# Two transformer layers with multi-head attention and expert feed-forward stages

A Trainium2 kernel in raw Bass, and a series of changes to it. Each change is traced through the code, then its result is given.

Five engine programs run side by side in one block and are ordered only by explicit semaphores. In each layer, attention goes through sixteen halves, each a group of four heads by 512 queries. `s_plan` lays out score units (`"S"`), maximum combines (`"K"`) and maximum rows (`"M"`), and PE passes the `"S"` and `"M"` entries through a ring of four PSUM banks between the steps of the current half. Pool splits the maxima into three parts, DVE copies them to `mrow`, and sync loads them into `Qs` with four DMAs per half on `m_ld`, which PE awaits before the half's steps. The output in bank 7 goes to `Osb`, its sums are inverted by DVE and broadcast by sync into `RB`, and Pool multiplies the two.

## The inputs

The reference program's inputs, by name, type and shape:

~~~text
L0_attn_x: float32 [2, 1024, 128]
L0_attn_Wq: float32 [128, 128]
L0_attn_bq: float32 [128]
L0_attn_Wk: float32 [128, 128]
L0_attn_bk: float32 [128]
L0_attn_Wv: float32 [128, 128]
L0_attn_bv: float32 [128]
L0_attn_Wp: float32 [128, 128]
L0_attn_bp: float32 [128]
L0_attn_bias_table: float32 [249, 16]
L0_attn_temperature: float32 [1]
L0_ffn_router_w: float32 [8, 128]
L0_ffn_expert_bias: float32 [8]
L0_ffn_w1: float32 [8, 256, 128]
L0_ffn_w3: float32 [8, 256, 128]
L0_ffn_w2: float32 [8, 128, 256]
L0_ffn_sw1: float32 [2, 256, 128]
L0_ffn_sw3: float32 [2, 256, 128]
L0_ffn_sw2: float32 [2, 128, 256]
L1_attn_W_Q: float32 [128, 128]
L1_attn_W_K: float32 [128, 128]
L1_attn_W_V: float32 [128, 128]
L1_attn_W_O: float32 [128, 128]
L1_ffn_ln1_w: float32 [128]
L1_ffn_ln1_b: float32 [128]
L1_ffn_ln2_w: float32 [128]
L1_ffn_ln2_b: float32 [128]
L1_ffn_smha_sim: float32 [128, 8]
L1_ffn_smha_gates: float32 [8]
L1_ffn_q_proj: float32 [8, 128, 128]
L1_ffn_k_proj: float32 [8, 128, 128]
L1_ffn_v_proj: float32 [8, 128, 128]
L1_ffn_o_proj: float32 [8, 128, 128]
L1_ffn_moe_sim: float32 [128, 8]
L1_ffn_moe_gates: float32 [8]
L1_ffn_w1: float32 [8, 128, 128]
L1_ffn_w2: float32 [8, 128, 128]
~~~

## The kernel

This version passes the check below. Parts that the changes do not touch are left out, as marked.

~~~python
import math
from contextlib import ExitStack
import concourse.bass as bass
from concourse import mybir
F32 = mybir.dt.float32
BF16 = mybir.dt.bfloat16
F32R = mybir.dt.float32r
ALU = mybir.AluOpType
ACT = mybir.ActivationFunctionType
AX = mybir.AxisListType
P = 128
C = 128
BATCH, SEQ = 2, 1024
TOK = BATCH * SEQ
NT = TOK // P
NC = TOK // 512
HEADS, HD = 16, 8
HG = 4
NG = HEADS // HG
GROUPS = BATCH * NG
KT = SEQ // P
PARTS = 3
PAIRS = HG // 2
HALVES = 2 * GROUPS
ROWS = 6 * HD
TROWS = ROWS + PARTS
Q_ROWS = ((0, 0, 3), (1, 3, 2), (2, 5, 1))
K_ROWS = ((0, 3), (3, 2), (5, 1))
RING = 4
EXP = 8
FFN_SEQ = EXP + 2
REL = 249
DREV = 384
NEG = -1.0e30
LN_EPS = 1e-5
class Chain:
    def __init__(self, eng, sem):
        self.eng, self.sem, self.n, self.term = eng, sem, 0, 0
    def link(self, ins):
        self.n += 1
        ins.then_inc(self.sem, 1)
        self.eng.wait_ge(self.sem, self.term + self.n)
    def enter(self, it, per):
        self.start, self.per, self.term = self.n, per, it * per
    def leave(self, iters):
        assert self.n - self.start == self.per, (self.n - self.start, self.per)
        self.n, self.term = self.start + self.per * iters, 0
def t_steps(layer, H):
    h = H % 2
    if layer == 0:
        return [(kt, 0) for kt in range(KT)]
    return [(kt, max(0, kt - 4 * h) * P) for kt in range(4 * h + 4)]
def s_units(layer, H):
    h = H % 2
    out = []
    for q in ((2, 3, 0, 1) if h == 0 else (4, 5, 6, 7)):
        width = SEQ if layer == 0 else (q + 1) * P
        for kh in range(2):
            w = min(512, width - 512 * kh)
            if w > 0:
                out += [("S", H, 2 * pr + hh, q, kh, w) for pr in range(PAIRS) for hh in range(2)]
    return out
LAG = (1, 2)
LEAD = (8, 8)
COMBINE_AFTER, MAX_AFTER = 1, 5
def s_stream(layer):
    stream, late, ends = [], [], []
    for H in range(HALVES):
        for n, what in enumerate(s_units(layer, H)):
            stream.append(what)
            late = [(name, K, k - 1) for name, K, k in late]
            stream += [(name, K) for name, K, k in late if k == 0]
            late = [x for x in late if x[2] > 0]
        ends.append(len(stream))
        late += [("K", H, COMBINE_AFTER), ("M", H, MAX_AFTER)]
    return stream + [(name, K) for name, K, k in late], ends
def two_halves(layer, H):
    return layer == 0 or H % 2 == 1
def cost(what):
    return what[5] + 60 if what[0] == "S" else 200
def s_plan(layer):
    stream, ends = s_stream(layer)
    marks = [ends[H + LAG[layer] - 1] + LEAD[layer] if H + LAG[layer] < HALVES else len(stream) for H in range(HALVES)]
    plan = []
    for H in range(HALVES):
        part = stream[marks[H]:marks[H + 1] if H + 1 < HALVES else len(stream)]
        steps = t_steps(layer, H)
        t_total, total = sum(512 - off for _, off in steps), sum(cost(x) for x in part)
        here, done, i, t_done = [[] for _ in steps], 0, 0, 512 - steps[0][1]
        for what in part:
            while i < len(steps) - 1 and done * t_total >= total * t_done:
                i += 1
                t_done += 512 - steps[i][1]
            here[i].append(what)
            done += cost(what)
        if layer == 1 and H == HALVES - 1:
            here[5].append(("C",))
        plan.append(here)
    return stream[:marks[0]], plan
def ring_of(layer):
    first, plan = s_plan(layer)
    place, n = {}, 0
    for what in first + [w for H in plan for step in H for w in step]:
        if what[0] != "K":
            place[what] = n
            n += 1
    return place, n
def block_net(nc, a, out):
    ctx = ExitStack()
    with ctx:
        def sb(name, shape, dt=F32):
            return ctx.enter_context(nc.sbuf_tensor(name, shape, dt))
        def sem(name):
            return ctx.enter_context(nc.semaphore(name))
        def dram(name, shape, dt):
            return nc.dram_tensor(name, shape, dt).ap()
# ... lines 117 to 121 left out
        PS = ctx.enter_context(nc.psum_tensor("PS", [P, 8 * 512], F32))
        def bank(n, lo=0, hi=512):
            return PS[:, n * 512 + lo:n * 512 + hi]
# ... lines 125 to 156 left out
        with ExitStack() as over:
            def part(name, kib, dt=F32R):
                return over.enter_context(nc.sbuf_tensor(name, [P, kib * 256], dt))
# ... lines 160 to 173 left out
        def at(kib, size):
            return arena[:, kib * 256:(kib + size) * 256]
        def bf(kib, size):
            return at(kib, size).bitcast(BF16)
# ... lines 178 to 182 left out
        V = at(64, 8).rearrange("p (g k c) -> p g k c", g=GROUPS, k=KT)
# ... lines 184 to 187 left out
        OT = at(100, 32).rearrange("p (g q) -> p g q", g=GROUPS)
# ... lines 189 to 198 left out
        RB = [fw[:, 0:1024].rearrange("p (s q) -> p s q", s=2), at(136, 4).rearrange("p (s q) -> p s q", s=2)]
        def gate_bufs(n):
            tmp = gate1_tmp if n == 1 else gate_tmp
            return [tmp[:, k * 128:(k + 1) * 128].rearrange("p (t e) -> p t e", e=EXP) for k in range(4)] + [
                tmp[:, 512:640].rearrange("p (e t) -> p e t", e=EXP)]
# ... lines 204 to 227 left out
        PT = at(80, 16).rearrange("p (k q) -> p k q", k=KT)
# ... lines 229 to 258 left out
        xhi_made, xlo_made, whi_made, wlo_made, ghi_made, glo_made = (sem(n) for n in (
            "xhi_made", "xlo_made", "whi_made", "wlo_made", "ghi_made", "glo_made"))
        att = [{n: sem(f"{n}{l}") for n in (
            "ld0", "ld1", "ld2", "ld3", "m_ld",
            "ring_full", "ring_free", "st_ps", "e_done", "av_done", "o_ev", "mx_ready", "mp_ready", "v_staged",
            "sum_in", "sum_inv", "sum_out", "rb_in", "r_done", "pj_ps", "pj_ev")}
            for l in range(2)]
        h_ld = [sem(f"h_ld{s}") for s in range(2)]
# ... lines 267 to 275 left out
        FIRST_LOADS, LATE_LOADS = 8, 20
        first_units, unit_plan, place, n_units = [], [], [], []
        for l in range(2):
            first_part, planned = s_plan(l)
            first_units.append(first_part)
            unit_plan.append(planned)
            where, count = ring_of(l)
            place.append(where)
            n_units.append(count)
        def steps_before(l, H):
            return sum(len(t_steps(l, K)) for K in range(H))
        def last_s(l, H):
            return max(place[l][w] for w in s_units(l, H)) + 1
        def two_before(l, H):
            return sum(1 for K in range(H + 1) if two_halves(l, K))
        def sum_step(l, H):
            return (4 if l == 0 else 3) if H % 2 == 0 or l == 0 else 4
        def ffn_experts(eng, expert, chain=None, per=0):
            expert(0, 0, 0, 0, 0)
            expert(1, 0, 8, 1, 1)
            with eng.Fori(0, 3) as it:
                if chain:
                    chain.enter(it, per)
                expert(it * 2 + 2, it * 16, 16, 0, 2)
                expert(it * 2 + 3, it * 16, 24, 1, 2)
            if chain:
                chain.leave(3)
            expert(8, 0, 64, 0, 2)
            expert(9, 0, 72, 1, 3)
        block = ctx.enter_context(nc.Block())
        @block.sync
        def _(sp):
# ... lines 308 to 310 left out
            first = [(dst[:, 0, :], a[name]) for dst, name in ((wq, "L0_attn_Wq"), (wk, "L0_attn_Wk"), (wv, "L0_attn_Wv"))]
            first += [(cols[:, k:k + 1], a[name].rearrange("(p a) -> p a", a=1)) for k, name in enumerate(("L0_attn_bq", "L0_attn_bk"))]
            first += [(temp, a["L0_attn_temperature"].partition_broadcast(P)), (bvb[:, :], a["L0_attn_bv"].partition_broadcast(P)),
                      (erow[:, 0, :], a["L0_ffn_expert_bias"].partition_broadcast(P))]
            assert len(first) == FIRST_LOADS
            for dst, src in first:
                sp.dma_start(dst, src).then_inc(w_in, 16)
# ... lines 318 to 320 left out
            for s in range(2):
                sp.dma_start(fw0[:, s, 0:768], a["ffn_w"][s]).then_inc(f_w[s], 16)
            late = [(router[:, k, 0:EXP], a[name]) for k, name in ((1, "L1_ffn_smha_sim"), (2, "L1_ffn_moe_sim"))]
            late += [(erow[:, k, :], a[name].partition_broadcast(P)) for k, name in ((1, "L1_ffn_smha_gates"), (2, "L1_ffn_moe_gates"))]
            late += [(cols[:, k:k + 1], a[name].rearrange("(p a) -> p a", a=1)) for k, name in enumerate((
# ... lines 326 to 333 left out
            def store_qk(l, b):
                sp.wait_ge(split_done, 4 * l + 2 * b + 1)
                for part, row, times in Q_ROWS:
                    src = qsp[:, part, b * SEQ:(b + 1) * SEQ]
                    for n in range(times):
                        dst = bass.AP(tensor=q_dram[l].tensor, offset=(b * HEADS * ROWS + (row + n) * HD) * SEQ,
                                      ap=[[ROWS * SEQ, HEADS], [SEQ, HD], [1, SEQ]])
                        sp.dma_start(dst, src).then_inc(qk_stored[l][b], 16)
                sp.wait_ge(split_done, 4 * l + 2 * b + 2)
                for row, parts in K_ROWS:
                    for n in range(parts):
                        dst = bass.AP(tensor=k_dram[l].tensor, offset=(b * HEADS * TROWS + (row + n) * HD) * SEQ,
                                      ap=[[TROWS * SEQ, HEADS], [SEQ, HD], [1, SEQ]])
                        sp.dma_start(dst, ksp[:, n, b * SEQ:(b + 1) * SEQ]).then_inc(qk_stored[l][b], 16)
            def load_stacks(l, n):
                for hh in range(2):
                    for dr, rows, at_ in ((q_dram[l], ROWS, q_at), (k_dram[l], TROWS, k_at)):
                        src = bass.AP(tensor=dr.tensor, offset=(2 * n * HG + hh) * rows * SEQ,
                                      ap=[[SEQ, rows], [2 * rows * SEQ, 2 * PAIRS], [1, SEQ]])
                        dst = bf(at_[2 * n], 8)[64 * hh:64 * hh + rows, :].rearrange("p (r t) -> p r t", r=2 * PAIRS)
                        sp.dma_start(dst, src).then_inc(att[l][f"ld{n}"], 16)
            def load_bias(G):
                parity = G % 2
                for j in range(HG):
                    src = bass.AP(tensor=drev_dram.tensor, offset=G * (HG * PARTS * DREV) + j * PARTS * DREV,
                                  ap=[[1, P], [DREV, PARTS], [1, 256]])
                    sp.dma_start(Hst[:, parity, j, :, :], src).then_inc(h_ld[parity], 16)
            def max_rows(l, H):
                A, G, h = att[l], H // 2, H % 2
                sp.wait_ge(A["ring_free"], place[l]["M", H] + 1)
                if H:
                    sp.wait_ge(A["m_ld"], 64 * H)
                for j in range(HG):
                    row, first = 64 * (j % 2) + ROWS, 12 * (PAIRS * (j % 2) + j // 2)
                    dst = Qs[G][row:row + PARTS, j // 2, 512 * h:512 * (h + 1)].rearrange("p (q t) -> p q t", t=P)
                    sp.dma_start(dst, mrow[first:first + 12, H % 2, :]).then_inc(A["m_ld"], 16)
            def sums_out(l, H):
                sp.wait_ge(att[l]["o_ev"], H + 1)
                sp.dma_start(sums[:, H % 2, :], Osb[HD:P:32, H % 2, :].rearrange("j (c e) -> j c e", e=16))\
                    .then_inc(att[l]["sum_in"], 16)
            def sums_back(l, H):
                A = att[l]
                sp.wait_ge(A["sum_inv"], H + 1)
                sp.dma_start(sum_dram[l][H].rearrange("j (c e) -> (j c) e", e=16), rsums[:, H % 2, :]).then_inc(A["sum_out"], 16)
                sp.wait_ge(A["sum_out"], 16 * (H + 1))
                if H >= 1:
                    sp.wait_ge(A["r_done"], H)
                src = bass.AP(tensor=sum_dram[l].tensor, offset=H * HG * 512, ap=[[512, HG], [0, 32], [1, 512]])
                sp.dma_start(RB[l][:, H % 2, :], src).then_inc(A["rb_in"], 16)
            def attention_feed(l, between=None):
                A = att[l]
                for H in range(LAG[l]):
                    max_rows(l, H)
                for H in range(HALVES):
                    if H >= 1:
                        sums_out(l, H - 1)
                    if l == 0 and H % 2 == 1 and H // 2 + 2 < GROUPS:
                        sp.wait_ge(A["st_ps"], HG * steps_before(l, H))
                        load_bias(H // 2 + 2)
                    if H >= 1:
                        sums_back(l, H - 1)
                    if H + LAG[l] < HALVES:
                        max_rows(l, H + LAG[l])
                    if between and H == HALVES - 1:
                        between()
                sums_out(l, HALVES - 1)
                sums_back(l, HALVES - 1)
            sp.wait_ge(ones_set, 1)
            for l in range(2):
                dst = bass.AP(tensor=k_dram[l].tensor, offset=ROWS * SEQ, ap=[[TROWS * SEQ, GROUPS * HG], [SEQ, PARTS], [1, SEQ]])
                sp.dma_start(dst, ones_rows).then_inc(ones_stored, 16)
            for b in range(BATCH):
                store_qk(0, b)
            sp.wait_ge(drev_ready, 1)
            for part in range(PARTS):
                for b in range(BATCH):
                    dst = drev_dram[b * NG:(b + 1) * NG, :, part, :].rearrange("g j n -> (g j) n")
                    sp.dma_start(dst, dpart[:, part, :]).then_inc(drev_stored, 16)
            sp.wait_ge(cb_ev, 1)
            sp.dma_start(comb_dram[0], combT[:, :]).then_inc(comb_stored, 16)
            sp.wait_ge(comb_stored, 16)
            for b in range(BATCH):
                sp.wait_ge(qk_stored[0][b], 16 * 12)
            sp.wait_ge(ones_stored, 16 * 2)
            comb_rows = comb_dram[0].rearrange("(e t) k -> e (t k)", e=EXP)
            def load_gate(e, slot):
                sp.dma_start(cwb[:, slot, :], comb_rows[e].partition_broadcast(P)).then_inc(f_c[slot], 16)
            load_gate(0, 1)
            def next_expert(n, slot, routed, first=False):
                sp.wait_ge(wlo_made, n + 1)
                sp.dma_start(fw0[:, slot, 0:768], a["ffn_w"][n + 2]).then_inc(f_w[slot], 16)
                if routed:
                    if not first:
                        sp.wait_ge(gw_made, n * 8)
                    load_gate(n + 1, slot)
            next_expert(0, 0, True, True)
            next_expert(1, 1, True)
            with sp.Fori(0, 2) as it:
                next_expert(it * 2 + 2, 0, True)
                next_expert(it * 2 + 3, 1, True)
            next_expert(6, 0, True)
            next_expert(7, 1, False)
            load_stacks(0, 0)
            load_stacks(0, 2)
            sp.wait_ge(drev_stored, 16 * PARTS * BATCH)
            sp.wait_ge(y_done, 8 * FFN_SEQ)
            load_bias(0)
            load_stacks(0, 1)
            load_bias(1)
            load_stacks(0, 3)
            attention_feed(0)
            sp.wait_ge(att[0]["r_done"], HALVES)
            sp.wait_ge(y_ev, NC)
            for n_, name in enumerate(("q_proj", "k_proj", "v_proj", "o_proj", "w1", "w2")):
                sp.dma_start(fw[:, n_ * 1024:(n_ + 1) * 1024].rearrange("p (e c) -> p e c", e=EXP),
                             a["L1_ffn_" + name].rearrange("e c h -> c e h")).then_inc(fw_in, 16)
            store_qk(1, 0)
            sp.wait_ge(qk_stored[1][0], 16 * 12)
            load_stacks(1, 0)
            load_stacks(1, 1)
            store_qk(1, 1)
            sp.wait_ge(z_ready, 12)
            sp.wait_ge(qk_stored[1][1], 16 * 12)
            load_stacks(1, 2)
            load_stacks(1, 3)
            rows = [comb_dram[n].rearrange("(e t) k -> e (t k)", e=EXP) for n in (1, 2)]
            def load_rw(n, *experts):
                for e in experts:
                    sp.dma_start(rwb[e], rows[n][e].partition_broadcast(P)).then_inc(rw_in[e], 16)
            def load_first_rw():
                sp.wait_ge(att[1]["ring_free"], place[1]["C",] + 1)
                sp.dma_start(comb_dram[1], combT[:, :]).then_inc(comb_stored, 16)
                sp.wait_ge(comb_stored, 32)
                sp.wait_ge(att[1]["st_ps"], HG * steps_before(1, 12))
                load_rw(0, 0, 1, 2, 3, 4, 5)
            attention_feed(1, load_first_rw)
            sp.wait_ge(att[1]["st_ps"], HG * steps_before(1, HALVES))
            load_rw(0, 6, 7)
            sp.wait_ge(cb_ev, 2)
            sp.dma_start(comb_dram[2], combT[:, :]).then_inc(comb_stored, 16)
            sp.wait_ge(comb_stored, 48)
            load_rw(1, *range(EXP))
            o_v = out.rearrange("b (t p) c -> p (b t) c", p=P)
            for c in range(NC):
                sp.wait_ge(fin_ev, c + 1)
                sp.dma_start(o_v[:, 4 * c:4 * c + 4, :], otok[:, 4 * c:4 * c + 4, :]).then_inc(stored, 16)
            sp.wait_ge(stored, 16 * NC)
        @block.gpsimd
        def _(pool):
            own = Chain(pool, pool_own)
            g = nc.gpsimd
# ... lines 485 to 510 left out
            def attention(l):
                A = att[l]
                pool.wait_ge(v_ev, 4 * (l + 1))
                def stage(G):
                    if G >= 2:
                        pool.wait_ge(A["av_done"], steps_before(l, 2 * (G - 1)))
                    src = V[:, G, :, :].rearrange("p k (j c) -> p k j c", j=HG)
                    g.tensor_copy(Vst[:, G % 2, :, :, 0:HD], src).then_inc(A["v_staged"], 1)
                def max_parts(H):
                    par = H % 2
                    if two_halves(l, H):
                        pool.wait_ge(A["mx_ready"], two_before(l, H))
                        src = mneg[:, par, :]
                    else:
                        pool.wait_ge(A["ring_free"], last_s(l, H))
                        src = mx[:, par, 0, :]
                    part = [mparts[:, par, :].rearrange("p (h a c) -> p h a c", h=HG, a=PARTS)[:, :, a, :] for a in range(PARTS)]
                    src = src.rearrange("p (h c) -> p h c", h=HG)
                    rest = mrest[:, par, :].rearrange("p (h c) -> p h c", h=HG)
                    own.link(g.tensor_copy(part[0], src))
                    own.link(g.tensor_tensor(rest, src, part[0], ALU.subtract))
                    own.link(g.tensor_copy(part[1], rest))
                    g.tensor_tensor(part[2], rest, part[1], ALU.subtract).then_inc(A["mp_ready"], 1)
                def normalise(H):
                    G, h = H // 2, H % 2
                    pool.wait_ge(A["rb_in"], 16 * (H + 1))
                    g.tensor_tensor(OT[:, G, 512 * h:512 * (h + 1)], Osb[:, h, :], RB[l][:, h, :], ALU.mult).then_inc(A["r_done"], 1)
                stage(0)
                for H in range(LAG[l]):
                    max_parts(H)
                for H in range(HALVES):
                    if H % 2 == 0 and H // 2 + 1 < GROUPS:
                        stage(H // 2 + 1)
                    if H + LAG[l] < HALVES:
                        max_parts(H + LAG[l])
                    if H >= 1:
                        normalise(H - 1)
                normalise(HALVES - 1)
            pool.wait_ge(const_done, 1)
            g.memset(ones_rows, 1.0).then_inc(ones_set, 1)
            pool.wait_ge(ones_set, 1)
            own.link(g.memset(Vst[:, :, :, :, :], 0.0))
            own.link(g.memset(Vst[:, :, :, :, HD:HD + 1], 1.0))
            for c in range(NC):
                part = slice(512 * c, 512 * (c + 1))
                pool.wait_ge(xhi_made, c + 1)
                g.tensor_tensor(x_r[1][:, part], xnT[:, part], x_r[0][:, part], ALU.subtract).then_inc(xlo_made, 1)
            def gate_units(n, n_term, base, slot, kind):
                if kind in (0, 3):
                    return
                pool.wait_ge(f_c[slot], (n_term + base - (8 if slot else 16)) + 16)
                for u in range(8):
                    pool.wait_ge(g_made, n_term + base + u + 1)
                    g_ = fg[:, u % 4, :]
                    g.tensor_tensor(g_, g_, cwb[:, slot, 512 * (u // 2):512 * (u // 2 + 1)], ALU.mult).then_inc(gw_made, 1)
            ffn_experts(pool, gate_units)
            attention(0)
            attention(1)
            pool.wait_ge(fw_in, 16 * 6)
            pool.wait_ge(lg_ps, 2)
            for n in range(3):
                w = fw[:, n * 1024:(n + 1) * 1024].rearrange("p (e c) -> p e c", e=EXP)
                own.link(g.tensor_copy(w_e_hi[n], w))
                g.tensor_tensor(w_e_lo[n], w, w_e_hi[n], ALU.subtract).then_inc(ew_split, 1)
# ... lines 575 to 583 left out
        def _(act):
            s = nc.scalar
            def copies(first, dst, count_from):
                for c in range(NC):
                    act.wait_ge(tr_ps, count_from + c + 1)
                    s.activation(dst(c), bank(first + c), ACT.Copy).then_inc(tr_ev, 1)
            def split_hi(l, b):
                part = slice(b * SEQ, (b + 1) * SEQ)
                for n, (src, dst) in enumerate(((q32, qsp), (k32, ksp))):
                    act.wait_ge(q_ev if n == 0 else k_ev, 4 * l + 2 * b + 2)
                    s.activation(dst[:, 0, part], src[:, part], ACT.Copy).then_inc(hi_done, 1)
                for n, (src, dst) in enumerate(((q32, qsp), (k32, ksp))):
                    act.wait_ge(rest_done, 4 * l + 2 * b + n + 1)
                    s.activation(dst[:, 1, part], src[:, part], ACT.Copy).then_inc(mid_done, 1)
            def rows_out(n, b_rows):
                act.wait_ge(rows_ps, n + 1)
                s.activation(lrow, bank(b_rows), ACT.Copy).then_inc(rows_ev, 1)
            def gate_exps(n):
                act.wait_ge(gx_ready, n)
                gated = gate_bufs(n - 1)[3]
                s.activation(gated[:, :, :], gated[:, :, :], ACT.Exp).then_inc(ge_ready, 1)
            def attention(l):
                A = att[l]
                def evac(H):
                    act.wait_ge(A["av_done"], steps_before(l, H + 1))
                    if H >= 2:
                        act.wait_ge(A["r_done"], H - 1)
                    s.activation(Osb[:, H % 2, :], bank(7), ACT.Copy).then_inc(A["o_ev"], 1)
                m = 0
# ... lines 613 to 627 left out
            def root_var(n):
                act.wait_ge(var_ready, n)
                s.activation(small[:, 2, :], small[:, 1, :], ACT.Sqrt).then_inc(rstd_ready, 1)
            def root_squares(n):
                act.wait_ge(ss_ready, n)
                s.activation(gl[:, n, 128:152], gl[:, n, 128:152], ACT.Sqrt).then_inc(norm_ready, 1)
# ... lines 634 to 652 left out
            def g_hi(base, u, gated):
                U = base + u
# ... lines 655 to 658 left out
                if not (isinstance(U, int) and U < 4):
                    act.wait_ge(y_done, U - 3)
                s.activation(g_r[0][:, u % 4, :], fg[:, u % 4, :], ACT.Copy).then_inc(ghi_made, 1)
            def silu_units(n, n_term, base, slot, kind):
                start = n_term + base
                for u in range(8):
# ... lines 665 to 672 left out
                    if u == 4 and not (isinstance(n, int) and n == FFN_SEQ - 1):
                        act.wait_ge(f_w[1 - slot], (start + 8 - (8 if slot == 0 else 0)) + 16)
                        if not (isinstance(start, int) and start == 0):
                            act.wait_ge(y_done, start)
                        s.activation(w_r[:, 1 - slot, 0, :], fw0[:, 1 - slot, 0:768], ACT.Copy).then_inc(whi_made, 1)
            act.wait_ge(cb_ev, 1)
            for b in range(BATCH):
                act.wait_ge(qk_stored[0][b], 16 * 12)
            ffn_experts(act, silu_units)
            for u in (6, 7):
                g_hi(72, u, False)
            act.wait_ge(y_done, 8 * FFN_SEQ)
            for c in range(NC):
                s.activation(n1T[:, 512 * c:512 * (c + 1)], bank(4 + c), ACT.Silu).then_inc(y_ev, 1)
            attention(0)
            copies(4, lambda c: xtok[:, 4 * c:4 * c + 4, :].rearrange("p t c -> p (t c)"), 8)
# ... lines 689 to 704 left out
            for c in range(NC):
                act.wait_ge(att[1]["pj_ps"], c + 1)
                if c == 0:
                    act.wait_ge(att[1]["v_staged"], GROUPS)
                s.activation(sT1[:, 512 * c:512 * (c + 1)], bank(c), ACT.Copy).then_inc(att[1]["pj_ev"], 1)
            with act.Fori(0, BATCH) as b:
                for e in range(EXP):
# ... lines 712 to 749 left out
                def expert_hi(u):
                    act.wait_ge(i_g, b * 16 + u + 1)
                    if u >= 4:
                        act.wait_ge(i_used, b * 16 + u - 3)
                    s.activation(gg_r[0][:, u % 4, :], gg[:, u % 4, :], ACT.Copy).then_inc(mhi_made, 1)
# ... lines 755 to 767 left out
        def _(dve):
            own = Chain(dve, dve_own)
            v = nc.vector
            mean, var, rs, dd = small[:, 0, :], small[:, 1, :], small[:, 2, :], small[:, 3, :]
            def layer_norm(n, src, dst, ready=None):
                for t in range(NT):
                    if ready and t % 4 == 0:
# ... lines 775 to 782 left out
                own.link(v.scalar_tensor_tensor(var, var, 1.0 / C, dd, ALU.mult, ALU.add))
                v.tensor_scalar(var, var, LN_EPS, None, ALU.add).then_inc(var_ready, 1)
                dve.wait_ge(rstd_ready, n)
                own.link(v.reciprocal(rs, rs))
                for t in range(NT):
                    ins = v.tensor_scalar(dst[:, t, :], src[:, t, :], mean[:, t:t + 1], rs[:, t:t + 1], ALU.subtract, ALU.mult)
                    if t % 4 == 3:
                        ins.then_inc(z_ready, 1)
            def split_rest(l, b):
                part = slice(b * SEQ, (b + 1) * SEQ)
# ... lines 793 to 798 left out
            def per_token(x):
                return x.unsqueeze(2).to_broadcast([P, NT, EXP])
            def per_expert(x):
                return x.unsqueeze(1).to_broadcast([P, NT, EXP])
            def gate_choice(n):
                lg, top2, act_mask, gated, _ = gate_bufs(n)
                def top(dst, src):
                    own.link(v.reduce_max(small[:, 7, :], src[:, :, :], axis=AX.X))
                    own.link(v.tensor_tensor(dst[:, :, :], src[:, :, :], per_token(small[:, 7, :]), ALU.is_equal))
                    own.link(v.tensor_tensor(dst[:, :, :], dst[:, :, :], per_expert(prefer[:, :]), ALU.mult))
                    own.link(v.reduce_max(small[:, 6, :], dst[:, :, :], axis=AX.X))
                    own.link(v.tensor_tensor(dst[:, :, :], dst[:, :, :], per_token(small[:, 6, :]), ALU.is_equal))
# ... lines 811 to 834 left out
            def gate_out(n):
                dve.wait_ge(cb_ps, 1 if n == 0 else 2)
                v.tensor_copy(combT[:, :], bank((1, None, 5)[n], 0, P)).then_inc(cb_ev, 1)
            def gate(n):
                gate_choice(n)
                gate_weights(n)
                gate_out(n)
            def by_tile(x):
                return x.rearrange("p (c k e) -> p c k e", c=NC, e=EXP)
            def logits_of(n):
                return bank(n).rearrange("p (k c e) -> p c k e", k=4, c=NC)
            def gate_raw(n):
                dve.wait_ge(lg_ps, n + 1)
                v.tensor_copy(by_tile(gl[:, n, 0:128]), logits_of(6)[:, :, :, 0:EXP])
                v.tensor_copy(gl[:, n, 128:144].rearrange("p (c k) -> p c k", c=NC), logits_of(6)[:, :, :, EXP])
                v.tensor_copy(gl[:, n, 144:152], bank(5, 0, EXP)).then_inc(ss_ready, 1)
# ... lines 851 to 859 left out
            def attention(l):
                A = att[l]
                def sequence(units):
                    for what in units:
                        if what[0] == "K":
                            H = what[1]
                            par = H % 2
                            if two_halves(l, H):
                                dve.wait_ge(A["ring_free"], last_s(l, H))
                                v.tensor_tensor(mneg[:, par, :], mx[:, par, 0, :], mx[:, par, 1, :], ALU.min).then_inc(A["mx_ready"], 1)
                            continue
                        U = place[l][what]
# ... lines 872 to 876 left out
                        elif what[0] == "M":
                            H = what[1]
                            if H >= 2:
                                dve.wait_ge(A["m_ld"], 64 * (H - 1))
                            v.tensor_copy(mrow[:, H % 2, :], bank(U % RING, 0, P)[0:48, :]).then_inc(A["ring_free"], 1)
                        else:
                            v.tensor_copy(combT[:, :], bank(U % RING, 0, P)).then_inc(A["ring_free"], 1)
                def invert(H):
                    par = H % 2
                    dve.wait_ge(A["sum_in"], 16 * (H + 1))
                    if H >= 2:
                        dve.wait_ge(A["sum_out"], 16 * (H - 1))
                    v.reciprocal(rsums[:, par, :], sums[:, par, :]).then_inc(A["sum_inv"], 1)
# ... lines 890 to 901 left out
            def x_ready(c):
                dve.wait_ge(x_in[c], 16)
# ... lines 904 to 925 left out
            def weights_lo(n, slot):
                dve.wait_ge(whi_made, n + 1)
                v.tensor_tensor(w_r[:, slot, 1, :], fw0[:, slot, 0:768], w_r[:, slot, 0, :], ALU.subtract).then_inc(wlo_made, 1)
# ... lines 929 to 947 left out
            def g_lo(base, u):
                U = base + u
                dve.wait_ge(ghi_made, U + 1)
                v.tensor_tensor(g_r[1][:, u % 4, :], fg[:, u % 4, :], g_r[0][:, u % 4, :], ALU.subtract).then_inc(glo_made, 1)
# ... lines 952 to 969 left out
            for c in range(NC):
                dve.wait_ge(att[0]["pj_ps"], c + 1)
                part = slice(512 * c, 512 * (c + 1))
                dve.wait_ge(y_ev, c + 1)
                own.link(v.scalar_tensor_tensor(n1T[:, part], bank(c), bp, n1T[:, part], ALU.add, ALU.mult))
                v.tensor_tensor(xT[:, part], xT[:, part], n1T[:, part], ALU.add).then_inc(att[0]["pj_ev"], 1)
            layer_norm(2, xtok, ztok, lambda c: dve.wait_ge(tr_ev, 8 + c + 1))
            for b in range(BATCH):
                for c in (2 * b, 2 * b + 1):
                    dve.wait_ge(q_ps, 4 + c + 1)
                    v.tensor_scalar(q32[:, 512 * c:512 * (c + 1)], bank(c), 1.0 / math.sqrt(HD), None, ALU.mult).then_inc(q_ev, 1)
                split_rest(1, b)
            values(1, 0)
            dve.wait_ge(z_ready, 8)
            layer_norm(3, ztok, zz)
            gate_raw(1)
            attention(1)
            dve.wait_ge(att[1]["pj_ev"], NC)
            with dve.Fori(0, BATCH) as b:
                own.enter(b, 16)
# ... lines 990 to 1006 left out
                for i in range(KT + 2):
                    if i < KT:
                        w = (i + 1) * P
                        dve.wait_ge(s1_ps, b * KT + i + 1)
                        own.link(v.reduce_max(small[:, 3, i:i + 1], PS[:, 1024 * (i % 2):1024 * (i % 2) + w], axis=AX.X))
                        v.tensor_scalar(small[:, 4, i:i + 1], small[:, 3, i:i + 1], -1.0, None, ALU.mult).then_inc(s1_max, 1)
                    if 1 <= i <= KT:
                        q = i - 1
                        w = (q + 1) * P
                        dve.wait_ge(s1_exp, b * KT + q + 1)
                        own.link(v.reciprocal(small[:, 6, q:q + 1], small[:, 5, q:q + 1]))
                        v.tensor_scalar(P1[q % 2][:, 0:w], P1[q % 2][:, 0:w], small[:, 6, q:q + 1], None, ALU.mult).then_inc(s1_p, 1)
                    if i >= 2:
                        q = i - 2
# ... lines 1021 to 1035 left out
            own.leave(2)
            layer_norm(4, xtok, ztok, lambda c: dve.wait_ge(tr_ev, 20 + c + 1))
            gate_raw(2)
            gate_logits(2)
# ... lines 1040 to 1063 left out
        def _(pe):
            def mm(out_, lhsT, rhs, start=True, stop=True):
                return nc.tensor.matmul(out_, lhsT, rhs, start=start, stop=stop)
            def split_mm(out_, w, x, start=True, stop=True):
                mm(out_, w[0], x[0], start=start, stop=False)
                mm(out_, w[0], x[1], start=False, stop=False)
                return mm(out_, w[1], x[0], start=False, stop=stop)
            def transposes(src, first, ready):
                for c in range(NC):
                    ready(c)
                    for k in range(4):
                        ins = nc.tensor.transpose(bank(first + c, P * k, P * (k + 1)), src(4 * c + k), ident[:, :])
                    ins.then_inc(tr_ps, 1)
            def project_qk(l, q_first, k_first, ready):
                for b in range(BATCH):
                    for w, first, done in ((wq, q_first, q_ps), (wk, k_first, k_ps)):
                        for c in (2 * b, 2 * b + 1):
                            ready(c)
                            mm(bank(first + c), w[:, l, :], xnT[:, 512 * c:512 * (c + 1)]).then_inc(done, 1)
            def project_v(l, first, ready):
                for c in range(NC):
                    ready(c)
                    for k in range(4):
                        t = 4 * c + k
                        ins = mm(bank(first + c, P * k, P * (k + 1)), xnT[:, t * P:(t + 1) * P], wv[:, l, :])
                    ins.then_inc(v_ps, 1)
            def comb_T(n, b_):
                pe.wait_ge(comb_ready, n + 1)
                nc.tensor.transpose(bank(b_, 0, P), gate_bufs(n)[4][:, :, :].rearrange("p e t -> p (e t)"), ident[:, :]).then_inc(cb_ps, 1)
# ... lines 1093 to 1110 left out
            def attention(l):
                A = att[l]
                def mask(out_, row, weights, moving):
                    for n, (w_, m_) in enumerate(zip(weights, moving)):
                        ins = mm(out_, w_[row:row + 64, :], m_[row:row + 64, :], start=False, stop=n == 1)
                    return ins
# ... lines 1117 to 1133 left out
                def ring_unit(what):
                    if what[0] == "K":
                        return
                    U = place[l][what]
# ... lines 1138 to 1180 left out
                def av_step(H, i):
                    steps = t_steps(l, H)
                    kt, off = steps[i]
                    G = H // 2
# ... lines 1185 to 1196 left out
                if l == 0:
                    pe.wait_ge(y_ev, NC)
                before = None
                for H in range(HALVES):
                    pe.wait_ge(A["m_ld"], 64 * (H + 1))
                    for i in range(len(t_steps(l, H))):
                        todo = unit_plan[l][H][i]
# ... lines 1204 to 1213 left out
                for c in range(NC):
                    pe.wait_ge(A["r_done"], (8, 8, 15, 16)[c])
                    for g in range(NG):
                        ins = mm(bank(c), wo[:, l, g, :], OT[:, (c // 2) * NG + g, 512 * (c % 2):512 * (c % 2 + 1)],
                                 start=g == 0, stop=g == NG - 1)
                    ins.then_inc(A["pj_ps"], 1)
            pe.wait_ge(const_done, 1)
            transposes(lambda t: xtok[:, t, :], 4, lambda c: pe.wait_ge(x_in[c], 16))
            transposes(lambda t: ztok[:, t, :], 0, lambda c: pe.wait_ge(z_ready, c + 1))
            pe.wait_ge(w_in, 16 * FIRST_LOADS)
            project_qk(0, 4, 0, lambda c: pe.wait_ge(tr_ev, 4 + c + 1))
            project_v(0, 4, lambda c: pe.wait_ge(q_ev, c + 1))
            pe.wait_ge(k_ev, 4)
            pe.wait_ge(router_in, 16)
            gate_rows(0, xnT, 0, 2)
            def up(start, u, slot):
                if not (isinstance(start, int) and start + u < 2):
                    pe.wait_ge(g_made, start + u - 1)
                x = [x_r[h][:, 512 * (u // 2):512 * (u // 2 + 1)] for h in range(2)]
                for n in range(2):
                    w0 = 256 * n + 128 * (u % 2)
                    ins = split_mm(bank(2 * (u % 2) + n), [w_r[:, slot, h, w0:w0 + 128] for h in range(2)], x)
                ins.then_inc(h_ps, 1)
            def down(start, u, slot, first, last):
                pe.wait_ge(glo_made, start + u + 1)
                w0 = 512 + 128 * (u % 2)
                split_mm(bank(4 + u // 2), [w_r[:, slot, h, w0:w0 + 128] for h in range(2)],
                         [g_r[h][:, u % 4, :] for h in range(2)], start=first and u % 2 == 0,
                         stop=last and u % 2 == 1).then_inc(y_done, 1)
            LAG = 3
            def ffn_expert(n, n_term, base, slot, kind):
# ... lines 1245 to 1262 left out
            attention(0)
            transposes(lambda t: xT[:, t * P:(t + 1) * P], 4, lambda c: pe.wait_ge(att[0]["pj_ev"], c + 1))
            transposes(lambda t: ztok[:, t, :], 0, lambda c: pe.wait_ge(z_ready, 4 + c + 1))
            project_qk(1, 0, 4, lambda c: pe.wait_ge(tr_ev, 12 + c + 1))
            project_v(1, 0, lambda c: pe.wait_ge(q_ev, 4 + c + 1))
            pe.wait_ge(k_ev, 8)
            transposes(lambda t: zz[:, t, :], 4, lambda c: pe.wait_ge(z_ready, 8 + c + 1))
            pe.wait_ge(tr_ev, 20)
            gate_rows(1, n1T, 4, 6)
# ... lines 1272 to 1274 left out
            pe.wait_ge(ew_split, 3)
            pe.wait_ge(att[1]["pj_ev"], NC)
            with pe.Fori(0, BATCH) as b:
                for e in range(EXP):
# ... lines 1279 to 1300 left out
                def p_transposes(qt):
                    pe.wait_ge(s1_p, b * KT + qt + 1)
                    if qt:
                        pe.wait_ge(pt_ev, b * KT + qt)
                    for k in range(qt + 1):
                        ins = nc.tensor.transpose(PS[:, 2048 + k * P:2048 + (k + 1) * P], P1[qt % 2][:, k * P:(k + 1) * P], ident[:, :])
                    ins.then_inc(pt_ps, 1)
                def values(half):
                    pe.wait_ge(pt_ev, b * KT + 4 * half + 4)
                    for kt in range(4 * half + 4):
                        off = max(0, kt - 4 * half) * P
                        ins = mm(bank(6 + half, off, 512), vtok[:, kt, :], PT[:, kt, off:512], start=kt == 0, stop=kt == 4 * half + 3)
                    ins.then_inc(o1_ps, 1)
# ... lines 1314 to 1328 left out
            transposes(lambda t: hsT[:, t * P:(t + 1) * P], 4, lambda c: None)
            transposes(lambda t: ztok[:, t, :], 0, lambda c: pe.wait_ge(z_ready, 12 + c + 1))
            pe.wait_ge(tr_ev, 28)
            gate_rows(2, xnT, 4, 6)
# ... lines 1333 to 1356 left out
_NAMES = ["L0_attn_x", "L0_attn_Wq", "L0_attn_bq", "L0_attn_Wk", "L0_attn_bk", "L0_attn_Wv", "L0_attn_bv", "L0_attn_Wp",
# ... lines 1358 to 1360 left out
def kernel(**inputs):
# ... lines 1362 to 1369 left out
    laid["bias_rev_T"] = x["L0_attn_bias_table"][::-1].T
    def experts(w1, w3, w2):
        down = w2.transpose(0, 2, 1).reshape(w2.shape[0], 2, 128, 128).transpose(0, 2, 1, 3).reshape(w2.shape[0], 128, 256)
        return np.concatenate([w1.transpose(0, 2, 1), w3.transpose(0, 2, 1), down], axis=2)
# ... lines 1374 to 1378 left out
    for name, value in laid.items():
        value = np.ascontiguousarray(value)
        arrays["in_" + name] = value
        args[name] = nc.dram_tensor("in_" + name, value.shape, mybir.dt.from_np(value.dtype), kind="ExternalInput").ap()
    out = nc.dram_tensor("out_x", (BATCH, SEQ, C), F32, kind="ExternalOutput").ap()
# ... lines 1384 to 1387 left out
~~~

## The check

Each version is built for the chip and then run in the instruction-level simulator with its race detector on. The run must end, and the outputs must be finite and agree with the reference within bounds. A version can fail by a data race (a PSUM bank conflict among them), a semaphore race, a deadlock, NaN or inf, wrong values, a read of memory that it has not written, or a refusal by the build. The simulator fills memory that was never written with NaN and refuses most reads of bytes that still belong to an earlier tile.

## Change 1, to the kernel above

This one passes the check and is taken as given; some later changes start from it.

~~~diff
--- before.py
+++ after.py
@@ -61,8 +61,11 @@
                 out += [("S", H, 2 * pr + hh, q, kh, w) for pr in range(PAIRS) for hh in range(2)]
     return out
 LAG = (1, 2)
-LEAD = (8, 8)
-COMBINE_AFTER, MAX_AFTER = 1, 5
+COMBINE_AFTER, MAX_AFTER = 1, (8, 5)
+def stands_before(layer, H, ends):
+    if layer == 0:
+        return ends[H] + 20
+    return ends[0] + 14 if H == 0 else ends[min(H + 1, HALVES - 1)] + 8
 def s_stream(layer):
     stream, late, ends = [], [], []
     for H in range(HALVES):
@@ -72,7 +75,7 @@
             stream += [(name, K) for name, K, k in late if k == 0]
             late = [x for x in late if x[2] > 0]
         ends.append(len(stream))
-        late += [("K", H, COMBINE_AFTER), ("M", H, MAX_AFTER)]
+        late += [("K", H, COMBINE_AFTER), ("M", H, MAX_AFTER[layer])]
     return stream + [(name, K) for name, K, k in late], ends
 def two_halves(layer, H):
     return layer == 0 or H % 2 == 1
@@ -80,7 +83,7 @@
     return what[5] + 60 if what[0] == "S" else 200
 def s_plan(layer):
     stream, ends = s_stream(layer)
-    marks = [ends[H + LAG[layer] - 1] + LEAD[layer] if H + LAG[layer] < HALVES else len(stream) for H in range(HALVES)]
+    marks = [min(stands_before(layer, H, ends), len(stream)) if H + 1 < HALVES else len(stream) for H in range(HALVES)]
     plan = []
     for H in range(HALVES):
         part = stream[marks[H]:marks[H + 1] if H + 1 < HALVES else len(stream)]
@@ -289,7 +292,7 @@
         def two_before(l, H):
             return sum(1 for K in range(H + 1) if two_halves(l, K))
         def sum_step(l, H):
-            return (4 if l == 0 else 3) if H % 2 == 0 or l == 0 else 4
+            return 3 if H % 2 == 0 or l == 0 else 4
         def ffn_experts(eng, expert, chain=None, per=0):
             expert(0, 0, 0, 0, 0)
             expert(1, 0, 8, 1, 1)
@@ -380,10 +383,12 @@
                     sp.wait_ge(A["r_done"], H)
                 src = bass.AP(tensor=sum_dram[l].tensor, offset=H * HG * 512, ap=[[512, HG], [0, 32], [1, 512]])
                 sp.dma_start(RB[l][:, H % 2, :], src).then_inc(A["rb_in"], 16)
-            def attention_feed(l, between=None):
+            def attention_feed(l, then):
                 A = att[l]
                 for H in range(LAG[l]):
                     max_rows(l, H)
+                    if H == 0:
+                        then.get(-1, nothing)()
                 for H in range(HALVES):
                     if H >= 1:
                         sums_out(l, H - 1)
@@ -394,10 +399,11 @@
                         sums_back(l, H - 1)
                     if H + LAG[l] < HALVES:
                         max_rows(l, H + LAG[l])
-                    if between and H == HALVES - 1:
-                        between()
+                    then.get(H, nothing)()
                 sums_out(l, HALVES - 1)
                 sums_back(l, HALVES - 1)
+            def nothing():
+                pass
             sp.wait_ge(ones_set, 1)
             for l in range(2):
                 dst = bass.AP(tensor=k_dram[l].tensor, offset=ROWS * SEQ, ap=[[TROWS * SEQ, GROUPS * HG], [SEQ, PARTS], [1, SEQ]])
@@ -436,26 +442,28 @@
             load_stacks(0, 0)
             load_stacks(0, 2)
             sp.wait_ge(drev_stored, 16 * PARTS * BATCH)
+            sp.wait_ge(y_done, 8 * (FFN_SEQ - 1))
+            load_bias(0)
             sp.wait_ge(y_done, 8 * FFN_SEQ)
-            load_bias(0)
-            load_stacks(0, 1)
-            load_bias(1)
-            load_stacks(0, 3)
-            attention_feed(0)
-            sp.wait_ge(att[0]["r_done"], HALVES)
-            sp.wait_ge(y_ev, NC)
-            for n_, name in enumerate(("q_proj", "k_proj", "v_proj", "o_proj", "w1", "w2")):
-                sp.dma_start(fw[:, n_ * 1024:(n_ + 1) * 1024].rearrange("p (e c) -> p e c", e=EXP),
-                             a["L1_ffn_" + name].rearrange("e c h -> c e h")).then_inc(fw_in, 16)
+            def second_stacks():
+                load_bias(1)
+                load_stacks(0, 1)
+            attention_feed(0, {-1: second_stacks, 1: lambda: load_stacks(0, 3)})
             store_qk(1, 0)
             sp.wait_ge(qk_stored[1][0], 16 * 12)
             load_stacks(1, 0)
-            load_stacks(1, 1)
             store_qk(1, 1)
-            sp.wait_ge(z_ready, 12)
-            sp.wait_ge(qk_stored[1][1], 16 * 12)
-            load_stacks(1, 2)
-            load_stacks(1, 3)
+            def later_batch():
+                sp.wait_ge(z_ready, 12)
+                sp.wait_ge(qk_stored[1][1], 16 * 12)
+                load_stacks(1, 2)
+                load_stacks(1, 3)
+            def ffn_weights():
+                sp.wait_ge(att[0]["r_done"], HALVES)
+                sp.wait_ge(y_ev, NC)
+                for n_, name in enumerate(("q_proj", "k_proj", "v_proj", "o_proj", "w1", "w2")):
+                    sp.dma_start(fw[:, n_ * 1024:(n_ + 1) * 1024].rearrange("p (e c) -> p e c", e=EXP),
+                                 a["L1_ffn_" + name].rearrange("e c h -> c e h")).then_inc(fw_in, 16)
             rows = [comb_dram[n].rearrange("(e t) k -> e (t k)", e=EXP) for n in (1, 2)]
             def load_rw(n, *experts):
                 for e in experts:
@@ -466,7 +474,7 @@
                 sp.wait_ge(comb_stored, 32)
                 sp.wait_ge(att[1]["st_ps"], HG * steps_before(1, 12))
                 load_rw(0, 0, 1, 2, 3, 4, 5)
-            attention_feed(1, load_first_rw)
+            attention_feed(1, {-1: lambda: load_stacks(1, 1), 0: later_batch, 3: ffn_weights, HALVES - 1: load_first_rw})
             sp.wait_ge(att[1]["st_ps"], HG * steps_before(1, HALVES))
             load_rw(0, 6, 7)
             sp.wait_ge(cb_ev, 2)
~~~

## Change 2, on top of change 1

~~~diff
--- before.py
+++ after.py
@@ -292,7 +292,7 @@
         def two_before(l, H):
             return sum(1 for K in range(H + 1) if two_halves(l, K))
         def sum_step(l, H):
-            return 3 if H % 2 == 0 or l == 0 else 4
+            return (4 if l == 0 else 3) if H % 2 == 0 or l == 0 else 4
         def ffn_experts(eng, expert, chain=None, per=0):
             expert(0, 0, 0, 0, 0)
             expert(1, 0, 8, 1, 1)
~~~

The change makes `sum_step` return 4 instead of 3 for layer 0, so the sums of a half are inverted one step later there. Two things are to be checked: whether `invert` at that step waits only for a `sum_in` that sync can already raise, and whether `sums_back` and the `max_rows` behind it still raise `m_ld` without needing work that PE holds back for it.

`t_steps(0, H)` has eight entries, so step 4 exists in every half of layer 0. During half H, `invert(H - 1)` waits for `sum_in` at 16 * H. `sums_out(0, H - 1)` raises it, the first call in sync's turn H, after `o_ev` reaches H. `evac(H - 1)` raises that after the AV steps of half H - 1 and `r_done` at H - 2, work of earlier halves. The `sum_out` wait asks for halves through H - 3, two turns back. None of these sources reads the inversion being awaited.

`sums_back(0, H - 1)` then waits for `sum_inv` at H and `r_done` at H - 1, and `max_rows(0, H + 1)` follows it. `("M", H + 1)` has index `ends[H + 1]` + 9, between marks `ends[H]` + 20 and `ends[H + 1]` + 20, so it belongs to part H; `("M", 15)` instead ends the stream, in part 14. Pool runs `max_parts(H + 1)` before `normalise(H - 1)`, and DVE's copy asks for `m_ld` at 64 * H. PE's wait for 64 * (H + 2) stands after part H, so nothing ahead of the later inversion in that part waits for the rows behind it, and the four DMAs supply the count.

Verdict: it passes the check.

Result: the version passed the check.

## Change 3, to the kernel above

~~~diff
--- before.py
+++ after.py
@@ -361,8 +361,6 @@
             def max_rows(l, H):
                 A, G, h = att[l], H // 2, H % 2
                 sp.wait_ge(A["ring_free"], place[l]["M", H] + 1)
-                if H:
-                    sp.wait_ge(A["m_ld"], 64 * H)
                 for j in range(HG):
                     row, first = 64 * (j % 2) + ROWS, 12 * (PAIRS * (j % 2) + j // 2)
                     dst = Qs[G][row:row + PARTS, j // 2, 512 * h:512 * (h + 1)].rearrange("p (q t) -> p q t", t=P)
~~~

The change removes from `max_rows` the wait for the previous halves' `m_ld` count before a half's four row DMAs are issued. Two things are to be checked: whether PE's wait for `64 * (H + 1)` on `m_ld` proves that half H's own rows are in `Qs`, and whether DVE's wait for `64 * (H - 1)` proves that `mrow[:, H % 2, :]` has been read before it is overwritten.

PE's line `pe.wait_ge(A["m_ld"], 64 * (H + 1))` asks for 64 before half 0, the sum of four DMAs of 16. In layer 1 `LAG` is 2, so `max_rows(1, 0)` and `max_rows(1, 1)` follow each other directly. What remains before the second is `ring_free` of `("M", 1)`. Its index is `ends[1]` + 6 = 56 and `marks[0]` is `ends[1]` + 8 = 58, so PE issues it before its wait for half 0.

No line therefore orders half 1's increments behind that wait. Eight DMAs can be in flight, and three of half 0 with one of half 1 also make 64. The Trainium skill's page on DMA says that completion is not FIFO per issuing engine and that a shared semaphore can satisfy a wait early. PE can then start half 0 with a row of `Qs` not yet landed, on a chip too.

DVE's `("M", 2)` copy also asks for 64, so `mrow[:, 0, :]` loses its proof as well. Its index, 74, lies in part 0, behind PE's wait, so PE's wait is met first.

Verdict: it fails with a semaphore race.

Result: the version failed with a semaphore race.

~~~text
SemaphoreRace: SP (I-500) increments semaphore 191:m_ld1 from 64 to 80 and is not ordered after PE (I-11890)'s wait for it >= 64, which can be met by SP (I-495) (incremented it to 16), SP (I-496) (incremented it to 32), SP (I-497) (incremented it to 48), SP (I-498) (incremented it to 64) and also by SP (I-496) (incremented it to 32), SP (I-497) (incremented it to 48), SP (I-498) (incremented it to 64) and this update: on hardware the wait may pass after either.
~~~

## Change 4, on top of change 1

~~~diff
--- before.py
+++ after.py
@@ -387,8 +387,6 @@
                 A = att[l]
                 for H in range(LAG[l]):
                     max_rows(l, H)
-                    if H == 0:
-                        then.get(-1, nothing)()
                 for H in range(HALVES):
                     if H >= 1:
                         sums_out(l, H - 1)
~~~

The change deletes from `attention_feed` the call of the `then` entry under key -1, which stood after `max_rows(l, 0)`. Two things are to be checked: whether `load_stacks(0, 1)` and `load_stacks(1, 1)` are issued on some path so that each layer's `ld1` reaches its awaited count, and whether `load_bias(1)` is issued so that `Hst` and `h_ld[1]` hold what group 1 needs.

The remaining lookup, `then.get(H, nothing)()`, takes H from 0 to 15, so the entries under -1 are called nowhere. They hold `second_stacks` for layer 0 and `load_stacks(1, 1)` for layer 1. `ld1` therefore receives none of its four DMAs of 16 in either layer. Those stacks serve groups 2 and 3, halves 4 to 7, so an earlier need comes first.

`load_bias(1)` is also only in `second_stacks`. `h_ld[1]` rises by 64 per odd group, and the next such load, `load_bias(3)`, stands in sync's turn 3. Group 1 begins with half 2. Layer 0 has `ends[1]` = 66, `marks[0]` = 52 and `marks[1]` = 86, so 18 units of half 2 lie in part 0, among half 0's steps.

PE, held there for group 1's 64 with `h_ld[1]` at 0, does not complete half 0. `av_done` stays short of `steps_before(0, 1)` = 8, so `evac(0)` does not raise `o_ev`. Sync's turn 1 waits in `sums_out(0, 0)` for `o_ev` at 1 and never gets to turn 3. The circle is closed.

Verdict: it deadlocks.

Result: the version deadlocked.

~~~text
DeadlockException: Deadlock detected!
simulate(): machine quiescent with 30 timeline(s) still parked — deadlock:
  core 0 I-1781: parked on SemWait { wait: SyncWait { sync_type: semaphore, id: 173, ant_name: Some("st_ps0"), wait_mode: sem_ge_imm, wait_value: Some(32), wait_reg: None }, receive_overhead_ns: 8 }
  core 0 I-1783: parked on DeviceAcquire { device: Engine { engine: Activation, component: WAIT_STAGE }, role: OTHER, parts: DeviceParts { mask: 65535, mode: 0 } }
  core 0 I-219: parked on SemWait { wait: SyncWait { sync_type: semaphore, id: 176, ant_name: Some("o_ev0"), wait_mode: sem_ge_imm, wait_value: Some(1), wait_reg: None }, receive_overhead_ns: 0 }
[cut]
~~~

## Change 5, to the kernel above

~~~diff
--- before.py
+++ after.py
@@ -382,8 +382,7 @@
                 sp.dma_start(RB[l][:, H % 2, :], src).then_inc(A["rb_in"], 16)
             def attention_feed(l, between=None):
                 A = att[l]
-                for H in range(LAG[l]):
-                    max_rows(l, H)
+                max_rows(l, 0)
                 for H in range(HALVES):
                     if H >= 1:
                         sums_out(l, H - 1)
~~~

The change replaces the loop over `range(LAG[l])` at the head of `attention_feed` with one call, `max_rows(l, 0)`, and leaves the calls of `max_rows(l, H + LAG[l])` as they were. Two things are to be checked: whether `max_rows` is issued once for every half of both layers, and whether `m_ld` reaches every count awaited by `max_rows`, DVE's `"M"` copies and PE.

With `LAG` = (1, 2), the loop's call `max_rows(l, H + LAG[l])` covers halves 1 to 15 in layer 0 and halves 2 to 15 in layer 1. The head now supplies half 0 only. Layer 0 therefore gets all sixteen halves, while layer 1 has no `max_rows(1, 1)`.

In layer 1 the head's four DMAs bring `m_ld` to 64, and PE passes its wait for half 0. `marks[0]` is 58 and `marks[1]` is 76, so `("M", 2)`, at `ends[2]` + 6 = 74, is issued in part 0. DVE's copy of it asks for 64, which is there, and raises `ring_free`. Sync's turn 0 calls `max_rows(1, 2)`, passes that `ring_free` wait and reaches `sp.wait_ge(A["m_ld"], 64 * H)` with H = 2: it needs 128 and finds 64.

The next increments are the four DMAs behind that very wait. PE at the head of half 1 asks for `64 * (H + 1)` = 128 as well, so part 1 is never issued. `("K", 3)`, at index 103 in part 1, then never raises `mx_ready` to 2, and Pool's `max_parts(3)` stops too.

Verdict: it deadlocks.

Result: the version deadlocked.

~~~text
DeadlockException: Deadlock detected!
simulate(): machine quiescent with 34 timeline(s) still parked — deadlock:
  core 0 I-1123: parked on SemWait { wait: SyncWait { sync_type: semaphore, id: 198, ant_name: Some("mx_ready1"), wait_mode: sem_ge_imm, wait_value: Some(2), wait_reg: None }, receive_overhead_ns: 35 }
  core 0 I-1125: parked on DeviceAcquire { device: Engine { engine: Pool, component: WAIT_STAGE }, role: OTHER, parts: DeviceParts { mask: 65535, mode: 0 } }
  core 0 I-1127: parked on DeviceAcquire { device: Engine { engine: Pool, component: WAIT_STAGE }, role: OTHER, parts: DeviceParts { mask: 65535, mode: 0 } }
  core 0 I-1129: parked on DeviceAcquire { device: Engine { engine: Pool, component: WAIT_STAGE }, role: OTHER, parts: DeviceParts { mask: 65535, mode: 0 } }
[cut]
~~~
